# A change to a kernel

A Trainium2 kernel in raw Bass. Each change is traced through the code before it is run; then its result is given, and at the end why.

## The inputs

The reference program's inputs, by name, type and shape:

~~~text
x: float32 [4, 512, 256]
fside_16xSxS_0: float32 [16, 512, 512]
cond_64: float32 [4, 64]
mask_BxS_bk0: bool [4, 512]
mask_BxS_bf1: bool [4, 512]
L0_cond_g_in: float32 [256]
L0_cond_null_attn_bias: float32 [16]
L0_cond_Wq: float32 [256, 1024]
L0_cond_Wkv: float32 [256, 128]
L0_cond_Wo: float32 [1024, 256]
L0_cond_g_out: float32 [256]
L0_ffn_weight: float32 [256, 256]
L1_cond_g_norm: float32 [256]
L1_cond_Wq: float32 [256, 1024]
L1_cond_Wkv: float32 [256, 128]
L1_cond_q_scale: float32 [64]
L1_cond_k_scale: float32 [64]
L1_cond_null_attn_bias: float32 [16]
L1_cond_w0: float32 [1, 256]
L1_cond_b0: float32 [256]
L1_cond_g0: float32 [256]
L1_cond_w1: float32 [256, 256]
L1_cond_b1: float32 [256]
L1_cond_g1: float32 [256]
L1_cond_w2: float32 [256, 16]
L1_cond_b2: float32 [16]
L1_cond_Wout: float32 [1024, 256]
L1_cond_g_out: float32 [256]
L1_ffn_w_router: float32 [256, 8]
L1_ffn_w1: float32 [8, 256, 1024]
L1_ffn_w2: float32 [8, 1024, 256]
L1_ffn_bias: float32 [1, 1, 256]
L2_cond_wt: float32 [8, 256]
L2_cond_wg: float32 [8, 64]
L2_cond_w_gate: float32 [8, 256, 128]
L2_cond_w_up: float32 [8, 256, 128]
L2_cond_w_down: float32 [8, 128, 256]
L2_cond_sw_gate: float32 [256, 256]
L2_cond_sw_up: float32 [256, 256]
L2_cond_sw_down: float32 [256, 256]
L2_ffn_Wr: float32 [256, 8]
L2_ffn_W1: float32 [8, 256, 1024]
L2_ffn_W2: float32 [8, 1024, 256]
L3_cond_g_norm: float32 [256]
L3_cond_Wq: float32 [256, 1024]
L3_cond_Wkv: float32 [256, 128]
L3_cond_q_scale: float32 [64]
L3_cond_k_scale: float32 [64]
L3_cond_null_attn_bias: float32 [16]
L3_cond_w0: float32 [1, 256]
L3_cond_b0: float32 [256]
L3_cond_g0: float32 [256]
L3_cond_w1: float32 [256, 256]
L3_cond_b1: float32 [256]
L3_cond_g1: float32 [256]
L3_cond_w2: float32 [256, 16]
L3_cond_b2: float32 [16]
L3_cond_Wout: float32 [1024, 256]
L3_cond_g_out: float32 [256]
L3_ffn_gate_w: float32 [8, 256]
L3_ffn_w1: float32 [8, 256, 512]
L3_ffn_w2: float32 [8, 512, 256]
L3_ffn_w3: float32 [8, 256, 512]
~~~

## The kernel

This version passes the check below. Parts that the changes do not touch are left out, as marked.

~~~python
from contextlib import ExitStack, contextmanager
import concourse.bass as bass
from concourse import mybir
F32 = mybir.dt.float32
BF16 = mybir.dt.bfloat16
I32 = mybir.dt.int32
U8 = mybir.dt.uint8
ALU = mybir.AluOpType
ACT = mybir.ActivationFunctionType
AX = mybir.AxisListType
ds = bass.ds
P = 128
B, S, D = 4, 512, 256
T = B * S
# ... lines 15 to 17 left out
H, DH = 16, 64
HP = H // 2
E = 8
EPS = 1e-5
NEG = -1e30
REV = 640
class Memory:
    cleared = []
# ... lines 26 to 30 left out
    def release(self):
        for semaphore in Memory.cleared:
# ... lines 33 to 35 left out
        Memory.cleared = self.semaphores
    def sb(self, name, shape, dt=F32):
        return self.stack.enter_context(self.nc.sbuf_tensor(f"{self.prefix}_{name}", shape, dt))
    def ps(self, name, shape, dt=F32):
        return self.stack.enter_context(self.nc.psum_tensor(f"{self.prefix}_{name}", shape, dt))
    def sem(self, name):
        self.semaphores.append(self.nc.alloc_semaphore(name=f"{self.prefix}_{name}"))
        return self.semaphores[-1]
# ... lines 44 to 66 left out
def row(ap_1d, partitions=P):
    n = ap_1d.shape[0]
    return ap_1d.rearrange("(a n) -> a n", a=1).to_broadcast([partitions, n])
def make_constants(nc, c, x):
    with ExitStack() as stack:
        m = Memory(nc, stack, "const")
        filled = m.sem("filled")
        done = m.sem("done")
        block = stack.enter_context(nc.Block())
        @block.sync
        def _(sp):
            sp.dma_start(c.x[:], x.rearrange("b (t p) d -> p (b t) d", p=P)).then_inc(c.x_loaded, 16)
        @block.gpsimd
        def _(pool):
# ... lines 81 to 94 stand in the diff
        J = range(len(layers))
        def each(name, shape, dt=F32):
            return [m.sb(f"{name}{j}", shape, dt) for j in J]
        w0, b0, g0, b1, g1 = (each(n, [P, D]) for n in ("w0", "b0", "g0", "b1", "g1"))
        w1, w2, b2 = each("w1", [P, KD, D]), each("w2", [P, KD, H]), each("b2", [H, 1])
        dist_i, dist = m.sb("dist_i", [P, QT], I32), m.sb("dist", [P, QT])
        hid, act, act_t = each("hid", [P, QT, D]), each("act", [P, QT, D]), each("act_t", [P, KD, S])
        stats, mv = each("stats", [P, QT, 6]), each("mv", [P, QT, 2])
        out_row = each("out_row", [H, REV])
        t_ps = [m.ps(f"t_ps{j}", [P, KD, S]) for j in J]
        h_ps = [m.ps(f"h_ps{j}", [P, QT, D]) for j in J]
        o_ps = [h_ps[j][0:H, 0:S // D, :].rearrange("p t d -> p (t d)") for j in J]
        loaded = [m.sem(f"loaded{j}") for j in J]
        rev_stored = [m.sem(f"rev_stored{j}") for j in J]
        names = "dist_made link mv_ready rooting rstd_ready pre_ready act_ready t_ready t_copied h_ready o_ready row_ready".split()
        (dist_made, link_s, mv_ready, rooting, rstd_ready, pre_ready, act_ready, t_ready, t_copied, h_ready, o_ready, row_ready) = (m.sem(x) for x in names)
# ... lines 111 to 113 left out
        def _(sp):
            for j, (w, _) in enumerate(layers):
                for dst, src in ((w0, w["w0"].rearrange("a n -> (a n)")), (b0, w["b0"]), (g0, w["g0"]), (b1, w["b1"]), (g1, w["g1"])):
                    sp.dma_start(dst[j][:], row(src)).then_inc(loaded[j], 16)
# ... lines 118 to 126 left out
        def _(pool):
            pool.iota(dist_i[:], pattern=[[-P, QT]], base=S - 1, channel_multiplier=-1).then_inc(dist_made, 1)
            for n in range(2):
                for j in J:
                    pool.wait_ge(mv_ready, QT * (N * n + j + 1))
                    inverse_root(pool, c, mv[j][:, :, 1], ALU.add, EPS, rooting, N * n + j + 1, rstd_ready)
        @block.vector
        def _(dve):
            linked = [0]
            def link(ins):
                linked[0] += 1
                ins.then_inc(link_s, 1)
                dve.wait_ge(link_s, linked[0])
            def statistics(j):
                for t in range(QT):
                    nc.vector.bn_stats(stats[j][:, t, :], hid[j][:, t, :]).then_inc(link_s, 1)
                linked[0] += QT
                dve.wait_ge(link_s, linked[0])
                for t in range(QT):
                    nc.vector.bn_aggr(mv[j][:, t, :], stats[j][:, t, :]).then_inc(mv_ready, 1)
            def normalise(n, j, g):
                dve.wait_ge(rstd_ready, N * n + j + 1)
                for t in range(QT):
                    nc.vector.tensor_scalar(hid[j][:, t, :], hid[j][:, t, :], mv[j][:, t, 0:1], mv[j][:, t, 1:2],
                                            ALU.subtract, ALU.mult).then_inc(link_s, 1)
                linked[0] += QT
                dve.wait_ge(link_s, linked[0])
                nc.vector.tensor_tensor(hid[j][:], hid[j][:], g[:].unsqueeze(1).to_broadcast([P, QT, D]), ALU.mult).then_inc(pre_ready, 1)
# ... lines 155 to 160 left out
            for j in J:
                nc.vector.memset(out_row[j][:, S:REV], NEG).then_inc(row_ready, 1)
            for j in J:
                dve.wait_ge(loaded[j], 16 * 8)
                for t in range(QT):
                    nc.vector.scalar_tensor_tensor(out=hid[j][:, t, :], in0=w0[j][:], scalar=dist[:, t:t + 1], in1=b0[j][:],
                                                   op0=ALU.mult, op1=ALU.add).then_inc(link_s, 1)
                linked[0] += QT
                dve.wait_ge(link_s, linked[0])
# ... lines 170 to 174 left out
            for j in J:
                dve.wait_ge(h_ready, j + 1)
                dve.wait_ge(act_ready, j + 1)
                link(nc.vector.tensor_tensor(hid[j][:], h_ps[j][:], b1[j][:].unsqueeze(1).to_broadcast([P, QT, D]), ALU.add))
# ... lines 179 to 183 left out
            for j in J:
                dve.wait_ge(o_ready, j + 1)
                nc.vector.tensor_scalar(out_row[j][:, 0:S], o_ps[j], b2[j][:, 0:1], None, ALU.add).then_inc(row_ready, 1)
# ... lines 187 to 218 left out
NULLS = 2 * DH + H
def attention_inputs(nc, c, l, w, cond, mask, stack, block):
    cosine = l != 0
# ... lines 222 to 224 left out
    wq = m.sb("wq", [P, KD, H * DH])
    mask_w = m.sb("mask_w", [P, T // 4], mybir.dt.uint32)
    mask_u = mask_w[:].bitcast(U8)
    null_bias = m.sb("null_bias", [P, H])
    null_k, nsq, nn = m.sb("null_k", [P, DH]), m.sb("nsq", [P, DH]), m.sb("nn", [P, 1])
    qs, ks = m.sb("qs", [P, DH]), m.sb("ks", [P, DH])
    stats, mv = m.sb("stats", [P, B, QT, 6]), m.sb("mv", [P, B, QT, 2])
    xn = c.h
    kf, ksq, kn = m.sb("kf", [P, B, QT, DH]), m.sb("ksq", [P, QT, DH]), m.sb("kn", [P, B, QT])
    kdup = [m.sb(f"kdup{n}", [P, QT, 2, DH]) for n in range(2)]
    sq = [m.sb(f"sq{n}", [P, H, DH]) for n in range(2)]
    q_sb = [m.sb(f"q_sb{n}", [P, H, DH]) for n in range(4)] if cosine else None
    qn = m.sb("qn", [P, NT, H])
# ... lines 238 to 250 stand in the diff
        sp.dma_start(g[:], w["g"].rearrange("(k p) -> p k", p=P)).then_inc(loaded, 16)
        sp.dma_start(null_k[:], row(cond[0:1, :].rearrange("a d -> (a d)"))).then_inc(loaded, 16)
        if cosine:
            sp.dma_start(qs[:], row(w["q_scale"])).then_inc(loaded, 16)
# ... lines 255 to 268 stand in the diff
        if cosine:
            pool.wait_ge(null_summed, 1)
            inverse_root(pool, c, nn[:], ALU.max, 1e-24, null_floored, 1, null_root)
        pool.wait_ge(loaded, 16 * n_loads)
        for b in range(B):
            if cosine:
                for j in range(QT):
                    t = QT * b + j
                    pool.wait_ge(q_summed, t + 1)
                    inverse_root(pool, c, qn[:, t, :], ALU.max, 1e-24, q_floored, t + 1, q_root)
                    if j == 1:
                        pool.wait_ge(k_summed, b + 1)
                        inverse_root(pool, c, kn[:, b, :], ALU.max, 1e-24, k_floored, b + 1, k_root)
                    pool.wait_ge(q_root, t + 1)
                    pool.wait_ge(kv_read, 3 * (b + 1))
                    pool.tensor_tensor(nulls_of(b, j), nulls_of(b, j), qn[:, t, :], ALU.mult).then_inc(nsn_scaled, 1)
                    pool.wait_ge(nsn_scaled, t + 1)
                    pool.tensor_tensor(nulls_of(b, j), nulls_of(b, j), null_bias[:], ALU.subtract).then_inc(nsn_ready, 1)
            else:
                pool.wait_ge(kv_read, 3 * (b + 1))
                for j in range(QT):
                    pool.tensor_tensor(nulls_of(b, j), nulls_of(b, j), null_bias[:], ALU.subtract).then_inc(nsn_ready, 1)
        pool.wait_ge(nsn_ready, NT)
    @block.vector
    def _(dve):
        linked = [0]
        def link(ins):
            linked[0] += 1
            ins.then_inc(link_s, 1)
            dve.wait_ge(link_s, linked[0])
        def null_and_mask():
            dve.wait_ge(loaded, 16 * n_loads)
            if cosine:
                nc.vector.tensor_tensor(nsq[:], null_k[:], null_k[:], ALU.mult).then_inc(link_s, 1)
                nc.vector.scalar_tensor_tensor(out=ks[:], in0=qs[:], scalar=8.0, in1=ks[:], op0=ALU.mult, op1=ALU.mult).then_inc(link_s, 1)
# ... lines 304 to 314 stand in the diff
            flat = wq[:].rearrange("p k (h d) -> p (k h) d", d=DH)
            pair = null_k[:].unsqueeze(1).to_broadcast([P, H, DH])
            for k in range(KD):
                link(nc.vector.scalar_tensor_tensor(out=sq[k][:], in0=flat[:, H * k:H * (k + 1), :], scalar=-1.0 if cosine else -DH ** -0.5, in1=pair,
                                                    op0=ALU.mult, op1=ALU.mult))
                nc.vector.tensor_reduce(wkv[:, k, 2 * DH:], sq[k][:], AX.X, ALU.add).then_inc(wn_ready, 1)
        def statistics(b):
            if l == 0:
                dve.wait_ge(c.x_loaded, 16)
            for t in range(QT):
                nc.vector.bn_stats(stats[:, b, t, :], c.x[:, QT * b + t, :]).then_inc(link_s, 1)
            linked[0] += QT
            dve.wait_ge(link_s, linked[0])
            for t in range(QT):
                nc.vector.bn_aggr(mv[:, b, t, :], stats[:, b, t, :]).then_inc(mv_ready, 1)
        def normalise(b):
            dve.wait_ge(rstd_ready, b + 1)
            for t in range(QT):
                nc.vector.tensor_scalar(xn[:, QT * b + t, :], c.x[:, QT * b + t, :], mv[:, b, t, 0:1], mv[:, b, t, 1:2],
                                        ALU.subtract, ALU.mult).then_inc(xn_ready, 1)
        def square_keys(b):
            dve.wait_ge(kv_read, 3 * (b + 1))
            link(nc.vector.tensor_tensor(ksq[:], kf[:, b, :, :], kf[:, b, :, :], ALU.mult))
            nc.vector.tensor_reduce(kn[:, b, :], ksq[:], AX.X, ALU.add).then_inc(k_summed, 1)
            dve.wait_ge(k_summed, b + 1)
        def keys(b):
            dve.wait_ge(kv_read, 3 * (b + 1))
            if cosine:
                dve.wait_ge(k_root, b + 1)
                link(nc.vector.tensor_tensor(kf[:, b, :, :], kf[:, b, :, :], kn[:, b, :].unsqueeze(2).to_broadcast([P, QT, DH]), ALU.mult))
            if b >= 2:
                dve.wait_ge(kt_ready, b - 1)
            for n in range(2):
                if cosine:
                    nc.vector.tensor_tensor(kdup[b % 2][:, :, n, :], kf[:, b, :, :], ks[:].unsqueeze(1).to_broadcast([P, QT, DH]), ALU.mult).then_inc(kdup_ready, 1)
                else:
                    nc.vector.tensor_scalar(kdup[b % 2][:, :, n, :], kf[:, b, :, :], DH ** -0.5, None, ALU.mult).then_inc(kdup_ready, 1)
        def sum_q(t):
            dve.wait_ge(q_squared, t + 1)
            nc.vector.tensor_reduce(qn[:, t, :], sq[t % 2][:], AX.X, ALU.add).then_inc(q_summed, 1)
        def keep_q(t):
            dve.wait_ge(q_copied, t + 1)
            dve.wait_ge(q_root, t + 1)
            nc.vector.tensor_tensor(q_sb[t % 4][:], q_sb[t % 4][:], qn[:, t, :].unsqueeze(2).to_broadcast([P, H, DH]), ALU.mult).then_inc(q_kept, 1)
        def take_qt(n):
            b, i = wide_q[n]
            dve.wait_ge(q_ready, n + 1)
            nc.vector.tensor_copy(c.qt[:, i, S * b:S * (b + 1)], q_ps[n // 2 % 2][:, n % 2, :]).then_inc(qt_copied_v, 1)
# ... lines 363 to 369 left out
        for b in range(B):
            if cosine:
# ... lines 372 to 395 left out
    def _(a):
        def take_xt(b):
            a.wait_ge(xt_ready, b + 1)
            for k in range(KD):
                nc.scalar.activation(c.xt[:, k, S * b:S * (b + 1)], x_ps[:, k, :], ACT.Copy, scale=g[:, k:k + 1]).then_inc(xt_copied, 1)
        def take_kv(b):
            a.wait_ge(kv_ready, b + 1)
            kv = x_ps[:].rearrange("p k s -> p (k s)").rearrange("p (k s) -> p k s", k=KD)[:, :, 0:2 * NULLS].rearrange("p k (t n) -> p k t n", n=NULLS)
            nc.scalar.activation(kf[:, b, :, :].rearrange("p (k t) d -> p k t d", k=KD), kv[:, :, :, 0:DH], ACT.Copy).then_inc(kv_read, 1)
            nc.scalar.activation(c.v[:, QT * b:QT * (b + 1), :].rearrange("p (k t) d -> p k t d", k=KD), kv[:, :, :, DH:2 * DH], ACT.Copy).then_inc(kv_read, 1)
            nc.scalar.activation(c.nsn[:, b, :, :].rearrange("p (k t) d -> p k t d", k=KD), kv[:, :, :, 2 * DH:], ACT.Copy).then_inc(kv_read, 1)
        def take_kt(b):
            a.wait_ge(kt_ready, b + 1)
            nc.scalar.activation(c.kt[:, b, :], x_ps[:, 0, :], ACT.Copy).then_inc(kt_copied, 1)
        def take_q(t):
# ... lines 411 to 417 left out
            else:
                a.wait_ge(wn_ready, KD)
            nc.scalar.activation(sq[t % 2][:].rearrange("p h d -> p (h d)"), flat, ACT.Square).then_inc(q_squared, 1)
        def turned_q(t):
            a.wait_ge(qt_ready, t + 1)
            nc.scalar.activation(c.qt[:, :, P * t:P * (t + 1)], qt_ps[:], ACT.Copy).then_inc(qt_copied_a, 1)
        def take_qt(n):
            b, i = wide_q[n]
            a.wait_ge(q_ready, n + 1)
            nc.scalar.activation(c.qt[:, i, S * b:S * (b + 1)], q_ps[n // 2 % 2][:, n % 2, :], ACT.Copy).then_inc(qt_copied_a, 1)
        a.wait_ge(loaded, 16 * n_loads)
# ... lines 429 to 456 left out
        a.wait_ge(kt_copied, B)
    @block.tensor
    def _(pe):
        def turn_x(b):
            pe.wait_ge(xn_ready, QT * (b + 1))
            if b:
                pe.wait_ge(kv_read, 3 * b)
# ... lines 464 to 466 left out
            last.then_inc(xt_ready, 1)
        def project_kv(b):
            pe.wait_ge(wn_ready, KD)
            if b:
                pe.wait_ge(kt_copied, b)
            for t in range(QT):
                tok = slice(S * b + t * P, S * b + (t + 1) * P)
                for k in range(KD):
                    last = nc.tensor.matmul(x_ps[:, t // 2, NULLS * (t % 2):NULLS * (t % 2 + 1)], c.xt[:, k, tok], wkv[:, k, :], start=(k == 0), stop=(k == KD - 1))
            last.then_inc(kv_ready, 1)
        def turn_k(b):
            pe.wait_ge(kdup_ready, 2 * (b + 1))
            pe.wait_ge(kv_read, 3 * (b + 1))
            if b + 1 < B:
                pe.wait_ge(xt_copied, KD * (b + 2))
            for t in range(QT):
                last = nc.tensor.transpose(x_ps[:, 0, t * P:(t + 1) * P], kdup[b % 2][:, t, :, :].rearrange("p n d -> p (n d)"), c.ident[:])
            last.then_inc(kt_ready, 1)
        def project_q(t):
# ... lines 486 to 488 left out
            for n in range(2):
                for k in range(KD):
                    last = nc.tensor.matmul(q_ps[t % 2][:, n, :], c.xt[:, k, P * t:P * (t + 1)], wq[:, k, S * n:S * (n + 1)], start=(k == 0), stop=(k == KD - 1))
# ... lines 492 to 499 left out
        def project_qt(n):
# ... lines 501 to 503 left out
            for k in range(KD):
                last = nc.tensor.matmul(q_ps[n // 2 % 2][:, n % 2, :], wq[:, k, P * i:P * (i + 1)], c.xt[:, k, S * b:S * (b + 1)], start=(k == 0), stop=(k == KD - 1))
            last.then_inc(q_ready, 1)
        pe.wait_ge(loaded, 16 * n_loads)
        turn_x(0)
        for b in range(B):
            pe.wait_ge(xt_copied, KD * (b + 1))
            if cosine:
# ... lines 512 to 531 left out
        if cosine:
            for t in (NT - 2, NT - 1):
                turn_q(t)
def rounds(engine, n, one):
    one(0, True, False)
    with engine.Fori(1, n - 1) as i:
        one(i, False, False)
    one(n - 1, False, True)
def counted(engine, value):
    return value if isinstance(value, int) else engine.to_reg(value)
def attention(nc, c, l, bias_of, causal_select):
    cosine = l != 0
    ORDER = (0, 3, 1, 2)
# ... lines 545 to 550 stand in the diff
            bias = [[m.sb(f"bias{n}{hh}", [P, S]) for hh in range(2)] for n in range(2)]
        else:
# ... lines 553 to 558 stand in the diff
        rb_sb = m.sb("rb_sb", [P, B, P])
        s_ps = [m.ps(f"s_ps{n}", [P, S]) for n in range(3)]
# ... lines 561 to 569 stand in the diff
        steps = [(i, q, b) for i in range(HP) for q in ORDER for b in range(B)]
        def bias_ap(i, q, hh):
            return bias[i % 2][hh][:, P * (QT - 1 - q):S] if cosine else bias[i % 2][hh][q][:]
        def turn_of(p):
            return p + max(0, (p - 2) // B)
        def turn_of_sums(G):
            return min((B + 1) * G + B + 2, NP + G)
        def turned_tile(e, blocks):
            return t_ps[e % 2][:, :, 0:blocks, :].rearrange("p n c s -> p c n s")
        def pt_and_turned(p):
            blocks = 2 * (steps[p][1] + 1)
            return pt[p % 4][:, 0:P * blocks].rearrange("p (c n s) -> p c n s", n=2, s=DH), turned_tile(turn_of(p), blocks)
        def group_ap(tile, G):
            i, q, _ = steps[B * G]
            return tile[:, :, q, 2 * i:2 * i + 2]
        def taken_by_vector(p):
            return steps[p][1] == 0 or p % 2 == 1
        @block.sync
        def _(sp):
            if cosine:
                sp.wait_ge(c.bands_stored, 32)
            for i in range(HP):
                if i >= 2:
                    sp.wait_ge(s_read, 2 * ROUND * (i - 1))
                if cosine:
                    for hh in range(2):
                        sp.dma_start(bias[i % 2][hh][:], bias_of(i, hh)).then_inc(bias_loaded[i % 2][0], 16)
                else:
                    for q in ORDER:
                        for hh in range(2):
                            sp.dma_start(bias[i % 2][hh][q][:], bias_of(i, hh, q)).then_inc(bias_loaded[i % 2][q], 16)
        @block.gpsimd
        def _(pool):
            def select(i, q):
                if causal_select:
                    pool.wait_ge(bias_loaded[i % 2][q], 32 * (i // 2 + 1))
                    for hh in range(2):
# ... lines 607 to 623 stand in the diff
                pool.tensor_copy(rexp[:], group_ap(rinv, G).unsqueeze(3).to_broadcast([P, B, 2, DH])).then_inc(rexp_ready, 1)
                pool.tensor_tensor(group_ap(c.p_null, G), group_ap(c.p_null, G), group_ap(rinv, G), ALU.mult).then_inc(null_out, 1)
            pool.wait_ge(null_out, NG)
        @block.vector
        def _(dve):
            def largest(p):
                i, q, b = steps[p]
                n = P * (q + 1)
                if p % B == 0:
                    if causal_select:
                        dve.wait_ge(bias_ready, 2 * (p // B + 1))
                    elif p % ROUND == 0:
                        dve.wait_ge(bias_loaded[i % 2][0], 32 * (i // 2 + 1))
                for hh in range(2):
                    h = 2 * i + hh
# ... lines 639 to 645 stand in the diff
                dve.wait_ge(turned, 2 * (e + 1))
                if p >= 4:
                    dve.wait_ge(pv_done, p - 3)
                nc.vector.tensor_copy(*pt_and_turned(p)).then_inc(t_copied[e % 2], 1)
            def invert(G):
                dve.wait_ge(sum_ready, G + 1)
                nc.vector.reciprocal(group_ap(rinv, G), group_ap(rsum, G)).then_inc(rinv_ready, 1)
            def put_out(G):
                i, q, _ = steps[B * G]
                e = turn_of_sums(G)
                dve.wait_ge(t_copied[e % 2], e // 2 + 1)
                dve.wait_ge(pv_done, B * (G + 1))
                nc.vector.tensor_tensor(c.out_t[:, i, :].rearrange("p (b q s) -> p b q s", b=B, q=QT)[:, :, q, :],
                                        o_ps[:], rb_sb[:], ALU.mult).then_inc(out_ready, 1)
            largest(0)
            for p in range(NP + B + 1):
                if p + 1 < NP:
# ... lines 663 to 665 left out
                if 2 <= p < NP + 2 and taken_by_vector(p - 2):
# ... lines 667 to 669 left out
            dve.wait_ge(out_ready, NG)
        @block.scalar
        def _(a):
            def exponentials(p):
                i, q, b = steps[p]
                n = P * (q + 1)
                for hh in range(2):
                    h = 2 * i + hh
                    a.wait_ge(s_read, 2 * p + hh + 1)
                    if p >= 4 and hh == 0:
                        a.wait_ge(turned, 2 * (turn_of(p - 4) + 1))
                    nc.scalar.activation(pr[p % 4][:, hh, 0:n], sc[p % 4][:, hh, 0:n], ACT.Exp, scale=-1.0, bias=nmax[:, b, q, h:h + 1],
                                         accum_out=rsum[:, b, q, h:h + 1]).then_inc(p_ready, 1)
            def null_keys(G):
                a.wait_ge(null_less, G + 1)
                nc.scalar.activation(group_ap(c.p_null, G), group_ap(c.p_null, G), ACT.Exp).then_inc(null_ready, 1)
            def take_pt(p):
                e = turn_of(p)
                a.wait_ge(turned, 2 * (e + 1))
                if p >= 4:
                    a.wait_ge(pv_done, p - 3)
                nc.scalar.activation(*pt_and_turned(p), ACT.Copy).then_inc(t_copied[e % 2], 1)
            def take_rb(G):
                e = turn_of_sums(G)
                a.wait_ge(turned, 2 * (e + 1))
# ... lines 695 to 697 left out
            for p in range(NP + 4):
                if p < NP:
                    exponentials(p)
                if p < NP and p % B == B - 1:
                    null_keys(p // B)
                if 2 <= p < NP + 2 and not taken_by_vector(p - 2):
                    take_pt(p - 2)
                if p % B == 3 and p > B:
                    take_rb(p // B - 1)
        @block.tensor
        def _(pe):
            def scores(p):
                i, q, b = steps[p]
                n = P * (q + 1)
                tok = slice(S * b + P * q, S * b + P * (q + 1))
                for hh in range(2):
                    d = slice(DH * hh, DH * (hh + 1))
# ... lines 715 to 725 stand in the diff
                if e >= 2:
                    pe.wait_ge(t_copied[e % 2], e // 2)
                for hh in range(2):
                    pe.wait_ge(p_ready, 2 * p + hh + 1)
                    for kb in range(q + 1):
                        for n in range(2):
                            d = slice(DH * n, DH * (n + 1))
                            last = nc.tensor.transpose(t_ps[e % 2][:, n, (q + 1) * hh + kb, :], pr[p % 4][d, hh, P * kb:P * (kb + 1)], c.ident[d, d])
                            if hh == 1 and kb == q:
                                last.then_inc(turned, 1)
            def turn_sums(G):
                e = turn_of_sums(G)
                pe.wait_ge(t_copied[e % 2], e // 2)
                pe.wait_ge(rexp_ready, G + 1)
                for b in range(B):
                    for n in range(2):
                        d = slice(DH * n, DH * (n + 1))
                        last = nc.tensor.transpose(t_ps[e % 2][:, n, b, :], rexp[d, b, :, :].rearrange("p n d -> p (n d)"), c.ident[d, d])
                        if b == B - 1:
                            last.then_inc(turned, 1)
            def values(p):
                _, q, b = steps[p]
# ... lines 748 to 751 left out
                for kb in range(q + 1):
                    for hh in range(2):
                        last = nc.tensor.matmul(o_ps[DH * hh:DH * (hh + 1), p % B, :], c.v[:, QT * b + kb, :],
                                                pt[p % 4][:, P * ((q + 1) * hh + kb):P * ((q + 1) * hh + kb + 1)], start=(kb == 0), stop=(kb == q))
                last.then_inc(pv_done, 1)
            scores(0)
            scores(1)
            for p in range(NP + 4):
                if p + 2 < NP:
                    scores(p + 2)
                if 1 <= p <= NP:
# ... lines 763 to 767 left out
def attention_output(nc, c, l, w_out, g_out, cond, later, stack, block):
# ... lines 769 to 774 left out
    pn_t = m.sb("pn_t", [H, 2, S])
# ... lines 776 to 778 left out
    two_banks = m.ps("two_banks", [P, KD, S])
    pn_ps, nw_ps = two_banks[:, 0, :], two_banks[:, 1, 0:D]
    loaded, cleared, cols_ready, nw_ready, nw_copied = (m.sem(x) for x in ("loaded", "cleared", "cols_ready", "nw_ready", "nw_copied"))
    pn_ready, pn_copied, y_ready, yn_ready, h_ready, link_s = (m.sem(x) for x in ("pn_ready", "pn_copied", "y_ready", "yn_ready", "h_ready", "link"))
    mv_ready, rooting, rstd_ready = m.sem("mv_ready"), m.sem("rooting"), m.sem("rstd_ready")
    @block.sync
    def _(sp):
        sp.dma_start(wo[:], w_out.rearrange("(c p) n -> p c n", p=P)).then_inc(loaded, 16)
        sp.dma_start(g[:], row(g_out)).then_inc(loaded, 16)
        for n in range(2):
            sp.dma_start(null_v[DH * n:DH * (n + 1), :], cond[1:2, :].rearrange("a d -> d a")).then_inc(loaded, 16)
# ... lines 790 to 792 left out
    def _(pool):
        pool.memset(null_cols[:], 0.0).then_inc(cleared, 1)
        pool.wait_ge(loaded, 64)
        for b in range(B):
# ... lines 797 to 799 left out
            pool.tensor_tensor(c.h[:, QT * b:QT * (b + 1), :], yn[:, b % 2, :, :], g[:].unsqueeze(1).to_broadcast([P, QT, D]),
                               ALU.mult).then_inc(h_ready, 1)
# ... lines 802 to 812 left out
    def _(dve):
        linked = [0]
        def link(ins):
            linked[0] += 1
            ins.then_inc(link_s, 1)
            dve.wait_ge(link_s, linked[0])
        dve.wait_ge(loaded, 64)
        dve.wait_ge(cleared, 1)
        flat = null_cols[:].rearrange("p c h -> p (c h)")
        for n in range(2):
            rows = slice(DH * n, DH * (n + 1))
            nc.vector.tensor_copy(flat[rows, n:n + (H + 2) * (HP - 1) + 1:H + 2], null_v[rows, :].to_broadcast([DH, HP])).then_inc(cols_ready, 1)
        for b in range(B):
            dve.wait_ge(y_ready, b + 1)
            for t in range(QT):
                nc.vector.bn_stats(stats[:, t, :], y_ps[b % 2][:, t, :]).then_inc(link_s, 1)
            linked[0] += QT
            dve.wait_ge(link_s, linked[0])
# ... lines 831 to 835 left out
            for t in range(QT):
                nc.vector.tensor_scalar(yn[:, b % 2, t, :], y_ps[b % 2][:, t, :], mv[:, t, 0:1], mv[:, t, 1:2],
                                        ALU.subtract, ALU.mult).then_inc(yn_ready, 1)
# ... lines 839 to 863 left out
class TernaryLinear:
    def __init__(self, nc, c, weight, stack):
# ... lines 866 to 870 left out
        self.s_ps = m.ps("s_ps", [P, 1])
        names = "loaded part_ready sum_ready w_ready wt_ready wt_copied ht_ready ht_copied y_ready x_ready link".split()
        (self.loaded, self.part_ready, self.sum_ready, self.w_ready, self.wt_ready, self.wt_copied, self.ht_ready, self.ht_copied,
         self.y_ready, self.x_ready, self.link_s) = (m.sem(x) for x in names)
    def prepare(self, block):
        nc, c, w, part, scale = self.nc, self.c, self.w, self.part, self.scale
        ROUND = 12582912.0
# ... lines 878 to 881 left out
        def _(dve):
            linked = [0]
            def link(ins):
                linked[0] += 1
                ins.then_inc(self.link_s, 1)
                dve.wait_ge(self.link_s, linked[0])
            dve.wait_ge(self.loaded, 16)
            nc.vector.tensor_reduce(part[:], w[:], AX.XY, ALU.add, apply_absolute_value=True).then_inc(self.part_ready, 1)
            dve.wait_ge(self.sum_ready, 1)
            link(nc.vector.tensor_scalar(scale[:], self.s_ps[:], 1.0 / (D * D), EPS, ALU.mult, ALU.max))
            link(nc.vector.reciprocal(part[:], scale[:]))
            link(nc.vector.tensor_scalar(w[:], w[:], part[:, 0:1], ROUND, ALU.mult, ALU.add))
            link(nc.vector.tensor_scalar(w[:], w[:], ROUND, -1.0, ALU.subtract, ALU.max))
            nc.vector.tensor_scalar(w[:], w[:], 1.0, None, ALU.min).then_inc(self.w_ready, 1)
        @block.tensor
        def _(pe):
            pe.wait_ge(self.part_ready, 1)
            nc.tensor.matmul(self.s_ps[:], c.ones_f[:], part[:], start=True, stop=True).then_inc(self.sum_ready, 1)
    def apply(self, block, h_ready, h_ps, y_ps, y_read):
        nc, c, w, w_t, h_t = self.nc, self.c, self.w, self.w_t, self.h_t
        @block.vector
        def _(dve):
            for b in range(B):
                dve.wait_ge(self.y_ready, b + 1)
                nc.vector.scalar_tensor_tensor(out=c.x[:, QT * b:QT * (b + 1), :], in0=y_ps[b % 2][:], scalar=self.scale[:, 0:1],
                                               in1=c.x[:, QT * b:QT * (b + 1), :], op0=ALU.mult, op1=ALU.add).then_inc(self.x_ready, 1)
# ... lines 908 to 936 left out
                if b < 2:
                    pe.wait_ge(y_read, QT * (B - 1 + b))
                else:
                    pe.wait_ge(self.x_ready, b - 1)
                for t in range(QT):
                    for k in range(KD):
                        last = nc.tensor.matmul(y_ps[b % 2][:, t, :], h_t[:, b % 2, k, P * t:P * (t + 1)], w_t[:, k, :],
                                                start=(k == 0), stop=(k == KD - 1))
                last.then_inc(self.y_ready, 1)
class Shared:
    pass
def shared(nc, stack):
    c = Shared()
# ... lines 950 to 955 stand in the diff
    c.x_loaded, c.bands_stored, c.rows_cleared = m.sem("x_loaded"), m.sem("bands_stored"), m.sem("rows_cleared")
    return c
def attention_memory(nc, stack, c, l):
    m = Memory(nc, stack, f"mem{l}")
    c.kt = m.sb("kt", [P, B, S])
    c.v = m.sb("v", [P, NT, DH])
    c.kmask = m.sb("kmask", [P, B, S], BF16)
    c.nsn, c.p_null = m.sb("nsn", [P, B, QT, H]), m.sb("p_null", [P, B, QT, H])
    c.qt = m.sb("qt", [P, HP, T])
    c.out_t = c.qt
def band_bias(band):
    def bias_of(i, hh):
        return band[i * 2 + hh, :, :]
# ... lines 969 to 975 left out
def route(nc, c, mx, src, w_router, sorted_rows, r, ahead, stack, block, after=None, beside=None, cond=None, w_cond=None):
# ... lines 977 to 979 left out
    g_t, wg_t = m.sb("g_t", [DH, B]), m.sb("wg_t", [DH, E])
# ... lines 981 to 986 left out
    base_i, base = m.sb("base_i", [P, E], I32), m.sb("base", [P, E])
# ... lines 988 to 994 left out
    x_ps = [m.ps(f"x_ps{n}", [P, S]) for n in range(2)]
    l_ps, r_ps = m.ps("l_ps", [P, NT, E]), m.ps("r_ps", [P, NT + 1, E])
    w_ps = r_ps[:, 0:KD, :]
    names = "loaded iota_ready iota_f wt_ready wr_ready xt_ready xt_copied logits_ready lg_ready exp_ready sel_ready rank_ready pos_ready link".split()
    (loaded, iota_ready, iota_f, wt_ready, wr_ready, xt_ready, xt_copied, logits_ready, lg_ready, exp_ready, sel_ready, rank_ready,
     pos_ready, link_s) = (m.sem(x) for x in names)
    scattered, scattered_0 = m.pool_dma_sem("scattered", NT * mx.top)
    n_loads = 3 if cond is not None else 1
# ... lines 1003 to 1014 left out
    def _(pool):
        pool.iota(desc_i[:], pattern=[[-1, E]], base=E, channel_multiplier=0).then_inc(iota_ready, 1)
        pool.iota(base_i[:], pattern=[[mx.cap, E]], base=0, channel_multiplier=0).then_inc(iota_ready, 1)
        pool.iota(edge_i[:], pattern=[[P, NT]], base=0, channel_multiplier=0).then_inc(iota_ready, 1)
        pool.iota(tile_i[:], pattern=[[1, mx.tiles]], base=0, channel_multiplier=0).then_inc(iota_ready, 1)
# ... lines 1020 to 1031 left out
    def _(a):
# ... lines 1033 to 1035 left out
        for b in range(B):
            for k in range(KD):
                a.wait_ge(xt_ready, KD * b + k + 1)
                nc.scalar.activation(c.xt[:, k, S * b:S * (b + 1)], x_ps[k][:], ACT.Copy).then_inc(xt_copied, 1)
# ... lines 1040 to 1044 left out
    def _(pe):
        if mx.by_rows:
            pe.wait_ge(loaded, 16 * n_loads)
# ... lines 1048 to 1050 left out
        for b in range(B + 1):
            if b < B:
                if after is not None:
                    pe.wait_ge(after[0], after[1] * QT * (b + 1))
                for k in range(KD):
                    if b >= 1:
                        pe.wait_ge(xt_copied, KD * (b - 1) + k + 1)
                    for t in range(QT):
                        last = nc.tensor.transpose(x_ps[k][:, P * t:P * (t + 1)], src[:, QT * b + t, P * k:P * (k + 1)], c.ident[:])
                    last.then_inc(xt_ready, 1)
            if b >= 1:
                pe.wait_ge(xt_copied, KD * b)
                if b == 1:
                    pe.wait_ge(loaded, 16 * n_loads)
# ... lines 1065 to 1081 left out
    def _(dve):
        linked = [0]
        V = nc.vector
        def link(ins):
            linked[0] += 1
            ins.then_inc(link_s, 1)
            dve.wait_ge(link_s, linked[0])
# ... lines 1089 to 1106 left out
        if mx.top == 2:
            V.tensor_tensor(sel[:, 0:NT, :], hot[0][:], hot[1][:], ALU.add).then_inc(sel_ready, 1)
# ... lines 1109 to 1155 left out
class CapacityWeights:
    def __init__(self, nc, stack, mx, w1, w2):
# ... lines 1158 to 1160 left out
        self.w1_loaded, self.w2_loaded = ([m.sem(f"{x}_loaded{n}") for n in range(2)] for x in ("w1", "w2"))
# ... lines 1162 to 1165 left out
def experts_by_capacity(nc, c, mx, cw, sorted_rows, expert_rows, r, func, bias=None):
# ... lines 1167 to 1169 left out
    with ExitStack() as stack:
# ... lines 1171 to 1178 left out
        xs_loaded = [m.sem(f"xs_loaded{n}") for n in range(2)]
        bias_sb = m.sb("bias", [P, D]) if bias is not None else None
        names = "xt_ready xt_copied h_ready hid_ready y_ready y_copied bias_loaded prepared".split()
        (xt_ready, xt_copied, h_ready, hid_ready, y_ready, y_copied, bias_loaded, prepared) = (m.sem(x) for x in names)
# ... lines 1183 to 1186 left out
        YT = max(CT // 2, 1)
# ... lines 1188 to 1190 left out
        def _(sp):
# ... lines 1192 to 1195 left out
            if bias is not None:
                sp.dma_start(bias_sb[:], row(bias.rearrange("a b d -> (a b d)"))).then_inc(bias_loaded, 16)
            with sp.Fori(0, R - 1) as i:
                for n in range(2):
                    done = sp.to_reg(i * (2 * YT) + YT * (n + 1) + 1)
                    sp.wait_ge(y_ready, 1)
                    sp.wait_ge(y_ready, done)
# ... lines 1203 to 1207 left out
        def _(pool):
            for rows in r.rows:
                pool.memset(rows[:], 0.0).then_inc(prepared, 1)
            if bias is not None:
                pool.wait_ge(bias_loaded, 16)
                pool.tensor_tensor(c.x[:], c.x[:], bias_sb[:].unsqueeze(1).to_broadcast([P, NT, D]), ALU.add).then_inc(prepared, 1)
            if r.rows:
                pool.wait_ge(prepared, len(r.rows) + (bias is not None))
            with pool.Fori(0, R) as i:
                for n in range(2):
                    done = pool.to_reg(i * (2 * YT) + YT * (n + 1) + 1)
                    pool.wait_ge(y_copied, 1)
                    pool.wait_ge(y_copied, done)
# ... lines 1221 to 1224 left out
        def _(pe):
            def turn(i, n):
                pe.wait_ge(xs_loaded[n], i * 16 + 16)
                for k in range(KD):
                    pe.wait_ge(xt_copied, i * (2 * KD) + KD * n + 1)
                    for t in range(CT):
                        last = nc.tensor.transpose(x_ps[k][:, P * t:P * (t + 1)], xs[n][:, t, P * k:P * (k + 1)], c.ident[:])
                    last.then_inc(xt_ready, 1)
            def first_products(i, n):
                pe.wait_ge(w1_loaded[n], i * 16 + 16)
                pe.wait_ge(xt_copied, i * (2 * KD) + KD * (n + 1) + 1)
# ... lines 1236 to 1266 left out
        def _(dve):
            def take_x(i, n):
                for k in range(KD):
                    dve.wait_ge(xt_ready, i * (2 * KD) + KD * n + k + 1)
                    dve.wait_ge(h_ready, i * (2 * FC) + 1)
                    nc.vector.tensor_copy(xs_t[n][:, k, :], x_ps[k][:, 0:cap]).then_inc(xt_copied, 1)
# ... lines 1273 to 1295 left out
class TileWeights:
    def __init__(self, nc, stack, mx, weights):
# ... lines 1298 to 1302 left out
        self.loaded = m.sem("loaded")
        self.loads = [(t[:], w.rearrange("e (k p) f -> p (e k) f", p=P), self.loaded)
                      for t, w in zip((self.wa, self.wb, self.wd), weights)]
def experts_by_tile(nc, c, mx, tw, sorted_rows, expert_rows, r):
    F = mx.hidden
    FC = F // P
    G = 4
    wa, wb, wd = tw.wa, tw.wb, tw.wd
    with ExitStack() as stack:
# ... lines 1312 to 1324 left out
        xs_loaded = [m.sem(f"xs_loaded{n}") for n in range(G)]
# ... lines 1326 to 1328 left out
        (xt_ready, xt_copied, ab_ready, act_ready, lin_ready, hid_ready, ht_ready, ht_copied, y_ready, y_copied) = (m.sem(x) for x in names)
# ... lines 1330 to 1333 left out
        def _(sp):
# ... lines 1335 to 1338 left out
            with sp.Fori(0, R - 1) as i:
                for n in range(G):
                    turned = sp.to_reg(i * G + n + 1)
                    sp.wait_ge(xt_ready, 1)
                    sp.wait_ge(xt_ready, turned)
                    load(i * G + G + n, n)
        @block.gpsimd
        def _(pool):
            with pool.Fori(0, R) as i:
                for n in range(G):
                    done = pool.to_reg(i * G + n + 1)
                    pool.wait_ge(y_copied, 1)
                    pool.wait_ge(y_copied, done)
# ... lines 1352 to 1355 left out
        def _(pe):
            def expert_of(t):
                return pe.value_load(r.owner[0:1, ds(t, 1)], min_val=0, max_val=E - 1)
            def turn_x(i, n, first):
# ... lines 1360 to 1362 left out
                last.then_inc(xt_ready, 1)
            def first_products(i, n, first, expert):
                pe.wait_ge(xt_copied, i * G + n + 1)
# ... lines 1366 to 1421 left out
        def _(dve):
            def take_x(i, n, first):
                dve.wait_ge(xt_ready, i * G + n + 1)
                if not (first and n < 2):
                    dve.wait_ge(ab_ready, i * G + n - 1)
                nc.vector.tensor_copy(xs_t[n % 2][:], x_ps[:]).then_inc(xt_copied, 1)
            def one(i, first, last):
                for n in range(G):
                    if n + 1 < G or not last:
                        take_x(i, n + 1, first)
                    if n < G:
# ... lines 1433 to 1441 left out
                        nc.vector.tensor_tensor(hid[n % 2][:], (lin if mx.gate else act)[n % 2][:], b_ps[n % 2][:, 0:F], ALU.mult).then_inc(hid_ready, 1)
            take_x(0, 0, True)
            rounds(dve, R, one)
def combine(nc, c, mx, expert_rows, r, start, dst, stack, block, rows=None):
# ... lines 1446 to 1448 left out
    cleared, added = m.sem("cleared"), m.sem("added")
    G = 4
    got = [m.pool_dma_sem(f"got{g}", G * mx.top) for g in range(NT // G)]
    @block.gpsimd
    def _(pool):
        if clear:
            pool.memset(rows[0][:, 0:NT // 2, :], 0.0).then_inc(cleared, 1)
            pool.wait_ge(cleared, 2)
# ... lines 1457 to 1461 left out
    def _(dve):
        if clear:
            nc.vector.memset(rows[0][:, NT // 2:, :], 0.0).then_inc(cleared, 1)
        for t in range(NT):
            if t % G == 0:
                dve.wait_ge(got[t // G][0], got[t // G][1] + 16 * G * mx.top)
            for k in range(mx.top):
                nc.vector.scalar_tensor_tensor(out=dst[:, t, :], in0=rows[k][:, t, :], scalar=r.weight[k][:, t:t + 1],
                                               in1=(start if k == 0 else dst)[:, t, :], op0=ALU.mult,
                                               op1=ALU.add).then_inc(added, 1)
                dve.wait_ge(added, mx.top * t + k + 1)
    return added, mx.top
class SharedExpert:
    def __init__(self, nc, c, w_gate, w_up, w_down, stack):
# ... lines 1476 to 1484 left out
        (self.loaded, self.gu_ready, self.act_ready, self.lin_ready, self.hid_ready, self.ht_ready, self.ht_copied, self.y_ready,
         self.h_ready) = (m.sem(x) for x in names)
# ... lines 1487 to 1572 left out
def build(nc, d, out):
# ... lines 1574 to 1583 left out
    Memory.cleared, Memory.pool_dma_semaphores = [], {}
    with ExitStack() as stack:
# ... lines 1586 to 1588 left out
        done = scratch("expert", [max(mx.rows for mx in mixtures.values()), D])
# ... lines 1590 to 1595 left out
        def attend(l, w, mask, bias_of, causal, w_out, later=(), beside=None, ternary=None):
# ... lines 1597 to 1678 left out
~~~

## The check

Each version is built for the chip and then run in the instruction-level simulator with its race detector on. The run must end, and the outputs must be finite and agree with the reference within bounds. A version can fail by a data race, a semaphore race, a deadlock, NaN or inf, wrong values, a read of memory that it has not written, or a refusal by the build. The simulator fills memory that was never written with NaN and refuses most reads of bytes that still belong to an earlier tile. The race detector takes semaphore waits and drains, with what follows from them, as order. Queue order serves between TensorE's matmuls and transposes, except in the row-tile case below; on another engine it does not order a compute instruction's write after an earlier compute instruction's read, whatever the distance. It also counts as data races, when nothing orders them, two engines on one PSUM bank and 32-partition quadrant, reads included; two matmuls from different row tiles of one tiling mode into one bank and quadrant; and two Pool instructions in which different Q7 cores both read or both write the same 16 partitions, the cores being counted from each operand's start partition. A wait on an engine's compute instruction covers its earlier compute instructions. Most reads of SBUF or PSUM bytes last written under another tensor's name are refused, padding included.

## Change 1, to the kernel above

~~~diff
--- before.py
+++ after.py
@@ -81,14 +81,17 @@
             pool.memset(c.ident[:], 0.0).then_inc(filled, 1)
             pool.memset(c.before[:], 1.0).then_inc(filled, 1)
             pool.memset(c.ones_b[:], 1.0).then_inc(done, 1)
+            pool.memset(c.lead[:], 0.0).then_inc(filled, 1)
             pool.memset(c.ones_f[:], 1.0).then_inc(done, 1)
             pool.memset(c.minus_half[:], -0.5).then_inc(done, 1)
-            pool.wait_ge(filled, 2)
+            pool.wait_ge(filled, 3)
+            pool.affine_select(out=c.lead[:], in_=c.lead[:], compare_op=ALU.not_equal, fill=1.0, base=-DH,
+                               pattern=[[0, P]], channel_multiplier=1).then_inc(done, 1)
             pool.affine_select(out=c.ident[:], in_=c.ident[:], compare_op=ALU.not_equal, fill=1.0, base=0,
                                pattern=[[-1, P]], channel_multiplier=1).then_inc(done, 1)
             pool.affine_select(out=c.before[:], in_=c.before[:], compare_op=ALU.is_gt, fill=0.0, base=0,
                                pattern=[[1, P]], channel_multiplier=-1).then_inc(done, 1)
-            pool.wait_ge(done, 5)
+            pool.wait_ge(done, 6)
 def relative_bias(nc, c, layers):
     with ExitStack() as stack:
         m = Memory(nc, stack, "rel")
@@ -238,13 +241,13 @@
     x_ps = m.ps("x_ps", [P, KD, S])
     q_ps = [m.ps(f"q_ps{n}", [P, 2, S]) for n in range(2)]
     qt_ps = m.ps("qt_ps", [P, HP, P])
-    names = "loaded cleared link xn_ready xt_ready xt_copied kv_ready kv_read kdup_ready kt_ready kt_copied wn_ready".split()
-    (loaded, cleared, link_s, xn_ready, xt_ready, xt_copied, kv_ready, kv_read, kdup_ready, kt_ready, kt_copied, wn_ready) = (m.sem(s) for s in names)
+    names = "loaded link xn_ready xt_ready xt_copied kv_ready kv_read kdup_ready kt_ready kt_copied wn_ready".split()
+    (loaded, link_s, xn_ready, xt_ready, xt_copied, kv_ready, kv_read, kdup_ready, kt_ready, kt_copied, wn_ready) = (m.sem(s) for s in names)
     names = "mv_ready rooting rstd_ready null_summed null_floored null_root k_summed k_floored k_root q_summed q_floored q_root".split()
     (mv_ready, rooting, rstd_ready, null_summed, null_floored, null_root, k_summed, k_floored, k_root, q_summed, q_floored, q_root) = (m.sem(s) for s in names)
     names = "q_ready q_copied q_squared q_kept qt_ready qt_copied_a qt_copied_v nsn_scaled nsn_ready".split()
     (q_ready, q_copied, q_squared, q_kept, qt_ready, qt_copied_a, qt_copied_v, nsn_scaled, nsn_ready) = (m.sem(s) for s in names)
-    n_loads = 7 + (2 if cosine else 0)
+    n_loads = 6 + (2 if cosine else 0)
     wide_q = [(b, i) for b in range(B) for i in range(HP)]
     @block.sync
     def _(sp):
@@ -255,14 +258,12 @@
             sp.dma_start(ks[:], row(w["k_scale"])).then_inc(loaded, 16)
         sp.dma_start(wkv[:, :, 0:2 * DH], w["Wkv"].rearrange("(k p) n -> p k n", p=P)).then_inc(loaded, 16)
         sp.dma_start(wq[:], w["Wq"].rearrange("(k p) n -> p k n", p=P)).then_inc(loaded, 16)
-        for n in range(2):
-            sp.dma_start(mask_w[DH * n:DH * n + 1, :], mask.rearrange("b s -> (b s)").rearrange("(a n) -> a n", a=1)).then_inc(loaded, 16)
+        sp.dma_start(mask_w[:], row(mask.rearrange("b s -> (b s)"))).then_inc(loaded, 16)
         sp.dma_start(null_bias[:], row(w["null_attn_bias"])).then_inc(loaded, 16)
     def nulls_of(b, n):
         return c.nsn[:, b, n, :]
     @block.gpsimd
     def _(pool):
-        pool.memset(c.kmask[:], 0.0).then_inc(cleared, 1)
         for b in range(B):
             pool.wait_ge(mv_ready, QT * (b + 1))
             inverse_root(pool, c, mv[:, b, :, 1], ALU.add, EPS, rooting, b + 1, rstd_ready)
@@ -304,11 +305,7 @@
                 linked[0] += 2
                 dve.wait_ge(link_s, linked[0])
                 nc.vector.tensor_reduce(nn[:], nsq[:], AX.X, ALU.add).then_inc(null_summed, 1)
-            dve.wait_ge(cleared, 1)
-            for n in range(2):
-                at = slice(DH * n, DH * n + 1)
-                link(nc.vector.tensor_scalar(c.kmask[at, :, :], mask_u[at, :].rearrange("a (b s) -> a b s", b=B), 1.0, -NEG,
-                                             ALU.subtract, ALU.mult))
+            link(nc.vector.tensor_scalar(c.kmask[:], mask_u.rearrange("p (b s) -> p b s", b=B), 1.0, -NEG, ALU.subtract, ALU.mult))
             if cosine:
                 dve.wait_ge(null_root, 1)
                 link(nc.vector.scalar_tensor_tensor(out=null_k[:], in0=null_k[:], scalar=nn[:, 0:1], in1=ks[:], op0=ALU.mult, op1=ALU.mult))
@@ -545,6 +542,7 @@
     NG = HP * QT
     NP = NG * B
     ROUND = QT * B
+    BM = 6
     with ExitStack() as stack:
         m = Memory(nc, stack, f"att{l}")
         if cosine:
@@ -553,6 +551,7 @@
             bias = [[[m.sb(f"bias{n}{hh}{q}", [P, P * (q + 1)]) for q in range(QT)] for hh in range(2)] for n in range(2)]
         sc = [c.h[:, QT * n:QT * (n + 1), :].rearrange("p t d -> p (t d)").rearrange("p (h s) -> p h s", h=2) for n in range(4)]
         pr = [m.sb(f"pr{n}", [P, 2, S]) for n in range(4)]
+        bm = [m.sb(f"bm{n}", [P, S]) for n in range(BM)]
         pt = [m.sb(f"pt{n}", [P, 2 * S]) for n in range(4)]
         nmax, rsum, rinv = (m.sb(x, [P, B, QT, H]) for x in ("nmax", "rsum", "rinv"))
         rexp = m.sb("rexp", [P, B, 2, DH])
@@ -561,9 +560,9 @@
         t_ps = [m.ps(f"t_ps{n}", [P, 2, 2 * QT, DH]) for n in range(2)]
         o_ps = m.ps("o_ps", [P, B, P])
         bias_loaded = [[m.sem(f"bias_loaded{n}{q}") for q in range(1 if cosine else QT)] for n in range(2)]
-        names = ("bias_ready s_ready s_read p_ready turned pv_done null_less null_ready sum_ready rinv_ready rexp_ready "
+        names = ("bias_ready masked s_ready s_read p_ready turned pv_done null_less null_ready sum_ready rinv_ready rexp_ready "
                  "out_ready null_out").split()
-        (bias_ready, s_ready, s_read, p_ready, turned, pv_done, null_less, null_ready, sum_ready, rinv_ready, rexp_ready,
+        (bias_ready, masked, s_ready, s_read, p_ready, turned, pv_done, null_less, null_ready, sum_ready, rinv_ready, rexp_ready,
          out_ready, null_out) = (m.sem(x) for x in names)
         t_copied = [m.sem(f"t_copied{n}") for n in range(2)]
         block = stack.enter_context(nc.Block())
@@ -607,17 +606,34 @@
                         diag = bias[i % 2][hh][q][:, P * q:P * (q + 1)]
                         pool.affine_select(out=diag, in_=diag, compare_op=ALU.is_ge, fill=NEG, base=0,
                                            pattern=[[-1, P]], channel_multiplier=1).then_inc(bias_ready, 1)
-            for q in ORDER[0:2]:
+            def mask_bias(p):
+                i, q, b = steps[p]
+                n = P * (q + 1)
+                if p % B == 0:
+                    if causal_select:
+                        pool.wait_ge(bias_ready, 2 * (p // B + 1))
+                    elif p % ROUND == 0:
+                        pool.wait_ge(bias_loaded[i % 2][0], 32 * (i // 2 + 1))
+                if p >= BM:
+                    pool.wait_ge(s_read, 2 * (p - BM) + 1)
+                pool.tensor_tensor(bm[p % BM][:, 0:n], bias_ap(i, q, 0), c.kmask[:, b, 0:n], ALU.add).then_inc(masked, 1)
+            for q in ORDER[0:3]:
                 select(0, q)
+            for p in range(BM):
+                mask_bias(p)
             for G in range(NG):
-                if G + 2 < NG:
-                    i, q, _ = steps[B * (G + 2)]
+                if G + 3 < NG:
+                    i, q, _ = steps[B * (G + 3)]
                     select(i, q)
                 pool.wait_ge(s_read, 2 * B * (G + 1))
                 pool.tensor_tensor(group_ap(c.p_null, G), group_ap(nmax, G), group_ap(c.nsn, G), ALU.subtract).then_inc(null_less, 1)
+                for p in range(B * G + BM, min(B * G + BM + 2, NP)):
+                    mask_bias(p)
                 pool.wait_ge(null_ready, G + 1)
                 pool.wait_ge(p_ready, 2 * B * (G + 1))
                 pool.tensor_tensor(group_ap(rsum, G), group_ap(rsum, G), group_ap(c.p_null, G), ALU.add).then_inc(sum_ready, 1)
+                for p in range(B * G + BM + 2, min(B * G + BM + 4, NP)):
+                    mask_bias(p)
                 pool.wait_ge(rinv_ready, G + 1)
                 if G:
                     pool.wait_ge(turned, 2 * (turn_of_sums(G - 1) + 1))
@@ -639,7 +655,9 @@
                     dve.wait_ge(s_ready, 2 * p + hh + 1)
                     if p >= 4:
                         dve.wait_ge(p_ready, 2 * (p - 4) + hh + 1)
-                    nc.vector.tensor_tensor_reduce(sc[p % 4][:, hh, 0:n], s_ps[(2 * p + hh) % 3][:, 0:n], bias_ap(i, q, hh), -1.0, c.nsn[:, b, q, h:h + 1],
+                    if hh == 0:
+                        dve.wait_ge(masked, p + 1)
+                    nc.vector.tensor_tensor_reduce(sc[p % 4][:, hh, 0:n], s_ps[(2 * p + hh) % 3][:, 0:n], bias_ap(i, q, 1) if hh else bm[p % BM][:, 0:n], -1.0, c.nsn[:, b, q, h:h + 1],
                                                    ALU.add, ALU.min, nmax[:, b, q, h:h + 1]).then_inc(s_read, 1)
             def take_pt(p):
                 e = turn_of(p)
@@ -715,11 +733,9 @@
                     k = 2 * p + hh
                     if k >= 3:
                         pe.wait_ge(s_read, k - 2)
-                    nc.tensor.matmul(s_ps[k % 3][:, 0:n], c.ones_b[d, :], c.kmask[d, b, 0:n], start=True, stop=False)
-                for hh in range(2):
-                    d = slice(DH * hh, DH * (hh + 1))
-                    k = 2 * p + hh
-                    nc.tensor.matmul(s_ps[k % 3][:, 0:n], c.qt[d, i, tok], c.kt[d, b, 0:n], start=False, stop=True).then_inc(s_ready, 1)
+                    if hh:
+                        nc.tensor.matmul(s_ps[k % 3][:, 0:n], c.lead[d, :], c.kmask[d, b, 0:n], start=True, stop=False)
+                    nc.tensor.matmul(s_ps[k % 3][:, 0:n], c.qt[d, i, tok], c.kt[d, b, 0:n], start=(hh == 0), stop=True).then_inc(s_ready, 1)
             def turn(p):
                 q = steps[p][1]
                 e = turn_of(p)
@@ -950,6 +966,7 @@
     m = Memory(nc, stack, "all")
     c.ident, c.ones_f, c.minus_half = m.sb("ident", [P, P]), m.sb("ones_f", [P, P]), m.sb("minus_half", [P, 1])
     c.before, c.ones_b = m.sb("before", [P, P], BF16), m.sb("ones_b", [P, P], BF16)
+    c.lead = m.sb("lead", [P, P], BF16)
     c.x, c.h = m.sb("x", [P, NT, D]), m.sb("h", [P, NT, D])
     c.xt = m.sb("xt", [P, KD, T])
     c.zero = m.sb("zero", [P, D])
~~~

### Trace

1. The hunks in order.
- Constants: new `c.lead` gets a memset and an `affine_select`; the `filled` wait goes 2 to 3, `done` 5 to 6.
- `attention_inputs`: semaphore `cleared` dropped, `n_loads` 7 to 6.
- One broadcast DMA into all of `mask_w` replaces two single-row DMAs; the Pool memset of `c.kmask` goes.
- VectorE writes `c.kmask[:]` on 128 partitions in one instruction.
- `attention`: `BM = 6`, six fp32 tiles `bm` of [128, 512], semaphore `masked`.
- Pool: `mask_bias`; `select` runs three groups ahead, not two.
- VectorE `largest`: head 0 reads `bm[p % BM]` after a `masked` wait.
- TensorE `scores`: the mask matmul only for `hh == 1`, with `c.lead`; order of the matmuls into `s_ps` changes.
- `shared`: `c.lead` [128, 128] bf16.

2. Constants. `filled` is raised by `ident`, `before`, `lead`: 3, the full count. `done`: `ones_b`, `ones_f`, `minus_half`, three selects: 6. By the pattern of `ident`, fill lands where the expression is zero; `-DH + partition` is zero at partition 64. So `lead[64:128, :]` has ones in its first row and zeros below.

3. Loads. Without cosine: `g`, `null_k`, `wkv`, `wq`, `mask_w`, `null_bias` = 6; with `qs`, `ks` 8. All waits use `16 * n_loads`. `row` broadcasts 512 words onto `mask_w` [128, 512] uint32; a repeated source is legal. The byte view is [128, 2048], rearranged to [128, 4, 512], the shape of `kmask`. `null_and_mask` opens with the `loaded` wait. The removed `cleared` wait ordered only the memset; the single write now covers every byte of `kmask`, and `link` completes it.

4. Values. `kmask = (mask - 1) * 1e30`, 0 or -1e30, alike on every partition. Head 1: `lead[d].T @ kmask[d]` gives row 64 of `kmask` on all 128 output partitions, the other 63 rows times zero, finite. Head 0: `bm = bias + kmask`, at worst -2e30, finite in fp32. The sum score + bias + mask is kept.

5. PSUM in `scores`. p = 0: k = 0 bank 0, k = 1 bank 1. p = 1: k = 2 bank 2, k = 3 bank 0 after `s_read >= 1`. Row tiles 0 and 64 alternate; can two meet in one bank? Reuse at k + 3 switches row tile, but `pe.wait_ge(s_read, k - 2)` covers the VectorE read of k - 3, which waited `s_ready` of that matmul. Both head 1 matmuls use rows 64 to 127, same tile, `start=True` then `start=False`. Head 0 has `start=True, stop=True`. Closed by that wait.

6. Pool order and `select`. NG = 32, NP = 128, ROUND = 16. `select` is called in both layer kinds and does nothing without `causal_select`. Prologue selects groups 0, 1, 2 (q = 0, 3, 1): `bias_ready` reaches 6 in group order. `mask_bias(0)` waits 2, `mask_bias(4)` waits 4. Trip G selects G + 3, then masks 4G + 6 to 4G + 9. p = 4G + 8 waits `bias_ready >= 2 * (G + 3)`, groups 0 to G + 2, issued a trip before. Last trips: G = 30 masks 126, 127, second range empty; G = 31 none. Every p is covered once, in order, so `masked >= p + 1` names step p.

7. Does the earlier `select` deadlock on a bias load? Group G + 3 first has round i at G = 4i - 3. The load for i >= 2 waits `s_read >= 32 * (i - 1)`, steps up to 16(i - 1) - 1. For i = 2, G = 5: steps 0 to 15 needed; trips 0 to 4 have masked up to 25. For i = 7, G = 25: steps to 95 needed; masked to 105. In general Pool has itself waited `s_read >= 8G = 32i - 24` in trip G - 1, above 32i - 32. With cosine, `mask_bias(16i)` falls in trip 4i - 2, after `s_read >= 8 * (4i - 1)`. The load can be issued in each case.

8. Ring `bm`. `mask_bias(p)` overwrites the slot read at step p - 6, hh = 0, increment number 2(p - 6) + 1: exactly the wait. p = 6 needs 1, p = 127 needs 243. In trip G the largest need, p = 4G + 9, is 8G + 7, below the 8G + 8 already waited, so it never blocks. `s_read` has VectorE as its only source. The earlier Pool write of the slot is ordered through `masked` then `s_read`.

9. Can VectorE wait on `masked` while Pool waits on VectorE? Pool's trip G needs `s_read >= 8(G + 1)`, steps to 4G + 3; masked to 4G + 5 by then. Before the second range it needs `p_ready >= 8(G + 1)` and `null_ready >= G + 1`. ScalarE reaches these with `exponentials(4G + 3)`, `null_keys(G)`, needing `turned` of step 4G - 1 and earlier copies, none past VectorE step 4G + 7. Then `rinv_ready >= G + 1` with masks to 4G + 9. Lines 663 to 665 and 667 to 669, which place `invert` and `put_out` in the VectorE loop, are left out. From the printed code, loop index p runs `largest(p + 1)`, the loop ends at p = NP + B = 132, and `take_rb(G)` runs at ScalarE p = 4G + 7. `invert(G)` must precede that turn of sums, whose place, for G up to 30, is 5G + 6 and lies just after `turn(4G + 5)`. As far as `masked` goes, `largest` up to 4G + 9, loop index 4G + 8, does not wait for `invert(G)`.

10. The reload of `bias`. The DMA for round i overwrites `bias[i % 2]` after `s_read >= 32(i - 1)`. Pool now reads `bias[..][0]`; is that read ordered? `largest(p)` waits `masked >= p + 1` before its increment, so all VectorE reads of round i - 2 follow Pool's reads. The order follows through the two waits.

11. Pool neighbours. `select` writes `diag` in place; `mask_bias` reads it after its `bias_ready` wait at `p % B == 0`, which holds for the rest of the group. The Trainium skill, "GPSIMD Engine Reference", warns that consecutive Pool instructions are no barrier between cores; all operands here start at partition 0, so each core keeps its 16 partitions. Operands are SBUF only; the path computes in fp32, with `kmask` in bf16. With cosine the waits `32 * (i // 2 + 1)` are full counts of two DMAs per round.

12. Space. `bm` adds 6 × 2 KiB = 12 KiB, `lead` 256 bytes. Printed attention phase, KiB: shared `x`, `h`, `xt` 48, about 2.5 small; `kt` 8, `v` 4, `kmask` 4, `nsn` and `p_null` 2, `qt` 64; `bias` 20 without cosine, `pr` 16, `pt` 16, `nmax` group 3, `rexp` 2, `rb_sb` 2, `bm` 12. About 203.5 KiB against roughly 208 usable. In bytes: 49152 + (512 + 512 + 4 + 768 + 1024) + 83968 + 20480 + 32768 + 3072 + 2048 + 2048 + 12288 = 208644, under about 212,800 by about 4,200. Lines 1597 to 1678, which could hold further live tensors, are left out. PSUM is unchanged.

13. No fault is found in the printed lines. The riskiest new access is Pool's overwrite of `bm[p % BM]`, closed by `pool.wait_ge(s_read, 2 * (p - BM) + 1)`, with the bias reload closed through `dve.wait_ge(masked, p + 1)`. The thin SBUF margin is the largest doubt left. The forecast is a pass.

Verdict before the run: it passes the check (chance of passing: 77 in 100).

### Result

The version passed the check. It also gave the right result on a Trainium2 chip.

## Why change 1 passed

A near version failed with a data race:

~~~text
RaceCondition: Serialization hazard (Pool instruction with Q7 core 4 writing SBUF partitions 64-79 then Pool instruction with Q7 core 0 writing SBUF partitions 64-79): the earlier instruction is Pool instruction #10 and engine Pool is only synchronized with Pool instructions through #8 when the current instruction issues; two Q7 cores both reading, or both writing, the same 16 SBUF partitions at the same time can corrupt data and hang the Pool engine (seen on trn2 hardware). Make the Pool engine wait for the earlier instruction's completion before it issues the current one.
Earlier instruction:
[cut]
~~~

From that version to this one:

~~~diff
--- before.py
+++ after.py
@@ -86,5 +86,6 @@
             pool.memset(c.minus_half[:], -0.5).then_inc(done, 1)
             pool.wait_ge(filled, 3)
-            pool.memset(c.lead[DH:DH + 1, :], 1.0).then_inc(done, 1)
+            pool.affine_select(out=c.lead[:], in_=c.lead[:], compare_op=ALU.not_equal, fill=1.0, base=-DH,
+                               pattern=[[0, P]], channel_multiplier=1).then_inc(done, 1)
             pool.affine_select(out=c.ident[:], in_=c.ident[:], compare_op=ALU.not_equal, fill=1.0, base=0,
                                pattern=[[-1, P]], channel_multiplier=1).then_inc(done, 1)
~~~

The easiest place to break was the building of `c.lead`, whose ones sit on partition 64 alone. The passing version writes them with `pool.affine_select(out=c.lead[:], ...)` over all 128 partitions, after `pool.wait_ge(filled, 3)` has completed the memset of `c.lead`. Its operands start at partition 0, as do those of the two selects after it, so each Q7 core keeps its own 16 partitions.

The near version used `pool.memset(c.lead[DH:DH + 1, :], 1.0)`. The check counts cores from each operand's start partition, so core 0 writes partitions 64-79 here, while a full-tile instruction gives them to core 4. The message shows that pair: core 4 first, core 0 second, with Pool synchronized only through #8 and the earlier one #10. The `filled` wait covers Pool through the memset of `c.lead`, the last to raise `filled`, so that is #8. The next two in the code are the memsets of `c.ones_f` and `c.minus_half`, which makes #10 the memset of `c.minus_half`; both come after the memset of `c.lead`, so the `filled` wait does not cover them.

The rule comes from the check and the message. The near version on a chip: not run.

The trace in hindsight. Step 2 decided it: counts 3 and 6 and fill at partition 64 recount correctly. It did not apply the Q7 rule to the constants; step 11 applied it only to `select` and `mask_bias`. Steps 5 and 8 closed the PSUM and `bm` risks.

Step 5: "Row tiles 0 and 64 alternate" holds head by head, that is from k to k + 1. Counted by matmul the order is 0, 64, 64, since head 1 issues two on rows 64-127, as the step itself says. Its bank argument holds.

Step 2 inferred the fill rule from `ident`. Step 9 rested on left-out lines and guessed where `invert` sits; step 12 rested on left-out allocations. The pass settles both: no deadlock, and the space fits.

To carry over. When a change adds a Pool instruction on a partition slice that does not start at 0, count its Q7 cores from that start partition, find every Pool instruction, earlier or later, in which a different Q7 core reads the same 16 partitions that it reads, or writes the same 16 that it writes, in any tensor, and check that a wait or an explicit drain on Pool covers the first of each pair before the second issues; operands that all start at partition 0 avoid the clash.
